# A change to a kernel

A Trainium2 kernel in raw Bass. Each change is traced through the code before it is run; then its result is given, and at the end why.

## The inputs

From the reference program:

~~~python
kernel_name = 'mk_xattn_seq_d2_seqx_r8_3dee25'
~~~

The reference program's inputs, by name, type and shape:

~~~text
x: float32 [2, 512, 128]
ctx_1024: float32 [2, 77, 128]
L0_xattn_ln1_g: float32 [128]
L0_xattn_ln1_b: float32 [128]
L0_xattn_ln2_g: float32 [128]
L0_xattn_ln2_b: float32 [128]
L0_xattn_ln3_g: float32 [128]
L0_xattn_ln3_b: float32 [128]
L0_xattn_a1_wq: float32 [128, 128]
L0_xattn_a1_wk: float32 [128, 128]
L0_xattn_a1_wv: float32 [128, 128]
L0_xattn_a1_wo: float32 [128, 128]
L0_xattn_a1_bo: float32 [128]
L0_xattn_a2_wq: float32 [128, 128]
L0_xattn_a2_wk: float32 [128, 128]
L0_xattn_a2_wv: float32 [128, 128]
L0_xattn_a2_wo: float32 [128, 128]
L0_xattn_a2_bo: float32 [128]
L0_xattn_ff_w1: float32 [128, 1024]
L0_xattn_ff_b1: float32 [1024]
L0_xattn_ff_w2: float32 [512, 128]
L0_xattn_ff_b2: float32 [128]
L0_xattn_d_q1: float32 [1]
L0_xattn_d_k1: float32 [1]
L0_xattn_d_v1: float32 [1]
L0_xattn_d_w1: float32 [1]
L0_xattn_d_q2: float32 [1]
L0_xattn_d_k2: float32 [1]
L0_xattn_d_v2: float32 [1]
L0_xattn_d_w2: float32 [1]
L1_xattn_W_qkv: float32 [128, 384]
L1_xattn_W_self_out: float32 [128, 128]
L1_xattn_W_q: float32 [128, 128]
L1_xattn_W_kv: float32 [128, 256]
L1_xattn_W_cross_out: float32 [128, 128]
L1_xattn_W1: float32 [128, 512]
L1_xattn_b1: float32 [512]
L1_xattn_W2: float32 [512, 128]
L1_xattn_b2: float32 [128]
L1_xattn_ln1_scale: float32 [128]
L1_xattn_ln1_bias: float32 [128]
L1_xattn_ln2_scale: float32 [128]
L1_xattn_ln2_bias: float32 [128]
L1_xattn_ln3_scale: float32 [128]
L1_xattn_ln3_bias: float32 [128]
~~~

## The kernel

This version passes the check below. Parts that the changes do not touch are left out, as marked.

~~~python
import struct
from contextlib import ExitStack
import concourse.bass as bass
from concourse import mybir
F32 = mybir.dt.float32
BF16 = mybir.dt.bfloat16
FP16 = mybir.dt.float16
ALU = mybir.AluOpType
ACT = mybir.ActivationFunctionType
AX = mybir.AxisListType
P = 128
B, N, M = 2, 512, 77
H, DH = 16, 8
NB = N // P
F1 = 1024
F2 = 512
NC = F2 // P
VE = DH + 1
SCALE = float(DH) ** -0.5
EPS0, EPS1 = 1e-5, 1e-6
RND = 1.5 * 2.0 ** 23
H16 = 1024.0
BIG = 1.0e30
PARTS = 3
DATA = PARTS * PARTS * DH
ROWS = DATA + PARTS
assert ROWS <= P
G4 = 4
ONES2 = struct.unpack("<f", struct.pack("<HH", 0x3F80, 0x3F80))[0]
HW = 5 * N // 2
KOFF = [0, N, 2 * N, N + 384]
# ... lines 32 to 38 stand in the diff
            "L1_xattn_ln3_scale", "L1_xattn_ln3_bias"]
VROWS = len(LN_NAMES) + F1 // P + F2 // P
COL_B1_0 = len(LN_NAMES)
COL_B1_1 = COL_B1_0 + F1 // P
SCALARS = ["L0_xattn_d_q1", "L0_xattn_d_k1", "L0_xattn_d_v1", "L0_xattn_d_w1",
           "L0_xattn_d_q2", "L0_xattn_d_k2", "L0_xattn_d_v2", "L0_xattn_d_w2"]
SQUARE = ["L0_xattn_a1_wq", "L0_xattn_a1_wk", "L0_xattn_a1_wv", "L0_xattn_a1_wo",
          "L0_xattn_a2_wq", "L0_xattn_a2_wk", "L0_xattn_a2_wv", "L0_xattn_a2_wo",
          "L1_xattn_W_self_out", "L1_xattn_W_q", "L1_xattn_W_cross_out"]
BIASES = ["L0_xattn_a1_bo", "L0_xattn_a2_bo", "L0_xattn_ff_b2", "L1_xattn_b2"]
def build(nc, ins, out):
    ctx = ExitStack()
    with ctx:
        def sb(name, shape, dt=F32):
            return ctx.enter_context(nc.sbuf_tensor(name, shape, dt))
        def sem(name):
            return ctx.enter_context(nc.semaphore(name))
        x = sb("x", [P, B * NB, P])
# ... lines 57 to 68 left out
        headmask = sb("headmask", [P, H])
        headmask4 = sb("headmask4", [P, G4])
        ones_k = sb("ones_k", [PARTS, N], BF16)
        ones_row = sb("ones_row", [1, P])
        scal_row = sb("scal_row", [1, 8])
        scal = sb("scal", [P, 8])
        rscal = sb("rscal", [P, 8])
        lgs = sb("lgs", [P, 2])
        ods = sb("ods", [P, 2])
        vrows = sb("vrows", [VROWS, P])
        cols = sb("cols", [P, VROWS])
        wsq = {n: sb("w_" + n, [P, P]) for n in SQUARE}
        wqkv = sb("wqkv", [P, 3 * P])
        wkv = sb("wkv", [P, 2 * P])
        bias_bc = {n: sb("bc_" + n, [P, P]) for n in BIASES}
        ffw1 = sb("ffw1", [P, F1])
        ffw2 = sb("ffw2", [P, NC, P])
        w1 = sb("w1", [P, F2])
        w2 = sb("w2", [P, NC, P])
        ctx_tok = sb("ctx_tok", [M, B, P])
        ctxT = sb("ctxT", [P, B * M])
        qt = sb("qt", [P, N])
        qt2 = sb("qt2", [P, N])
# ... lines 92 to 102 stand in the diff
        pexp = arena[:, 0:8 * N].rearrange("p (r j q n) -> p r j q n", r=2, j=2, q=2)
        kscaled = arena[:, 8 * N:9 * N]
        psums = sb("psums", [P, 2, 2])
        rsum = sb("rsum", [P, 2, 2])
        prec = sb("prec", [P, 2, 2])
        nmax = sb("nmax", [P, 2, 2])
        share = sb("share", [P, 6 * N])
        p16 = share[:, 0:4 * N].bitcast(FP16).rearrange("p (r j q n) -> p r j q n", r=2, j=2, q=2)
        pT = share[:, 4 * N:6 * N].bitcast(BF16).rearrange("p (j q k n) -> p j q k n", j=2, q=2, k=NB)
        otok = sb("otok", [P, B, N])
        oT = xhat[:].rearrange("p n d -> p (n d)")
        k2T = sb("k2T", [P, B * M], BF16)
        k2bd = sb("k2bd", [P, B, G4, M], BF16)
        v2i = sb("v2i", [M, B, P], BF16)
        kT1 = sb("kT1", [P, B * M])
        k1bd = sb("k1bd", [P, B, G4, M])
        v1x = sb("v1x", [M, B * H * VE + 32])
        xs, xp0, xp1, xn0, xn1 = (arena[:, k * H * M:(k + 1) * H * M].rearrange("p (h m) -> p h m", h=H)
# ... lines 121 to 130 left out
        qp, kp = ([t[:, (3 * w) * N // 2:(3 * w + 3) * N // 2].bitcast(BF16).rearrange("p (t n) -> p t n", t=PARTS)
# ... lines 132 to 137 left out
        nmp = sb("nmp", [P, NB, PARTS, H], BF16)
        nmT = sb("nmT", [PARTS * H, N], BF16)
        pt1 = arena[:].rearrange("p (r g n) -> p r g n", r=2, g=GH)
        gact = sb("gact", [P, 2, N])
        gg = arena[:, GH * HW:GH * HW + NC * B * N].rearrange("p (c n) -> p c n", c=NC)
        ps = ctx.enter_context(nc.psum_tensor("ps", [P, 8, N], F32))
        scr_i = nc.dram_tensor("scr_i", [B, 1 + PARTS, P, N], BF16, kind="Internal").ap()
        scr_q = nc.dram_tensor("scr_q", [B, PARTS, P, N], BF16, kind="Internal").ap()
        scr_k = nc.dram_tensor("scr_k", [B, 2 * PARTS - 1, P, N], BF16, kind="Internal").ap()
        scr_m = nc.dram_tensor("scr_m", [B, PARTS * H, N], BF16, kind="Internal").ap()
        ld = {n: sem("ld_" + n) for n in ["x0", "x1", "ln1", "rows", "scal", "w_a1", "w_ctx", "w_a2", "wo", "ctx",
                                          "bias", "ff", "l1a", "l1b"]}
        k_ident, k_head, k_rest, k_ids = (sem("k_" + n) for n in ["ident", "head", "rest", "ids"])
        consts_dve = sem("consts_dve")
        cols_ps = sem("cols_ps")
        cols_all = sem("cols_all")
        ln_chain, ln_var, ln_rstd, ln_xhat, ln_T, ln_out = (sem("ln_" + n) for n in
                                                            ["chain", "var", "rstd", "xhat", "T", "out"])
# ... lines 156 to 164 stand in the diff
        c_ready, c_kv1, c_bd = (sem("c_" + n) for n in ["ready", "kv1", "bd"])
        bias_in = sem("bias_in")
        ctx_T = sem("ctx_T")
        ctx_Ts = sem("ctx_Ts")
        x_scores, x_max, x_sub, x_exp, x_chain, x_norm, x_16, x_T, x_evac, x_pv = (sem("x_" + n) for n in
            ["scores", "max", "sub", "exp", "chain", "norm", "16", "T", "evac", "pv"])
        y_scores, y_max, y_sub, y_exp, y_T, y_evac, y_pv, y_ox, y_oT, y_rec, y_norm = (sem("y_" + n) for n in
            ["scores", "max", "sub", "exp", "T", "evac", "pv", "ox", "oT", "rec", "norm"])
        f_mm, f_act, f_mul, f_out, g_mm, g_act, g_out = (sem("f_" + n) for n in
            ["mm", "act", "mul", "out", "mm1", "act1", "out1"])
        s_hi, s_r, s_mid, s_lo, s_v, s_ones, y_q, s_w = (sem("s_" + n) for n in
            ["hi", "r", "mid", "lo", "v", "ones", "yq", "w"])
        k_ones = sem("k_ones")
        k_head4 = sem("k_head4")
        s_scr, k_scr = ([sem(n + str(b)) for b in range(B)] for n in ["s_scr", "k_scr"])
        s_stk = {n + str(b): sem("s_stk_" + n + str(b)) for n in "qk" for b in range(B)}
        m_scores, m_max, m_chain, m_parts, m_T, m_Ts, m_scr, m_row = (sem("m_" + n) for n in
            ["scores", "max", "chain", "parts", "T", "Ts", "scr", "row"])
        p_scores, p_exp, p_pv, p_ox, p_T, p_rec, p_norm = (sem("p_" + n) for n in
            ["scores", "exp", "pv", "ox", "T", "rec", "norm"])
        stored = sem("stored")
        block = ctx.enter_context(nc.Block())
        def tok(b):
            return slice(NB * b, NB * b + NB)
        def feat(b):
            return slice(N * b, N * b + N)
# ... lines 191 to 197 left out
            return 4 * b, 4 * b + 1
        def after_attention(g):
            return [1, 2, 4, 5][g // B]
        def bank16(k):
            return ps[:, k, :].bitcast(FP16)
        @block.sync
        def _(sp):
            xv = ins["x"].rearrange("b (n p) d -> p (b n) d", p=P)
            def row(n, r):
                return sp.dma_start(vrows[r:r + 1, :], ins[n].rearrange("(a n) -> a n", a=1))
            sp.dma_start(x[:, tok(0), :], xv[:, tok(0), :]).then_inc(ld["x0"], 16)
            for r in range(2):
                row(LN_NAMES[r], r).then_inc(ld["ln1"], 16)
            sp.dma_start(x[:, tok(1), :], xv[:, tok(1), :]).then_inc(ld["x1"], 16)
            for n in ["L0_xattn_a1_wq", "L0_xattn_a1_wk", "L0_xattn_a1_wv"]:
                sp.dma_start(wsq[n][:], ins[n]).then_inc(ld["w_a1"], 16)
            sp.dma_start(ctx_tok[:], ins["ctx_1024"].rearrange("b m d -> m b d")).then_inc(ld["ctx"], 16)
# ... lines 215 to 220 stand in the diff
                .then_inc(ld["rows"], 16)
            sp.dma_start(vrows[COL_B1_1:VROWS, :], ins["L1_xattn_b1"].rearrange("(a n) -> a n", n=P))\
                .then_inc(ld["rows"], 16)
            for n in BIASES:
                sp.dma_start(bias_bc[n][:], ins[n].partition_broadcast(P)).then_inc(ld["bias"], 16)
            for n in ["L0_xattn_a1_wo", "L0_xattn_a2_wo"]:
                sp.dma_start(wsq[n][:], ins[n]).then_inc(ld["wo"], 16)
            sp.dma_start(wsq["L0_xattn_a2_wq"][:], ins["L0_xattn_a2_wq"]).then_inc(ld["w_a2"], 16)
            sp.dma_start(ffw1[:], ins["L0_xattn_ff_w1"]).then_inc(ld["ff"], 16)
            sp.dma_start(ffw2[:], ins["L0_xattn_ff_w2"].rearrange("(c p) n -> p c n", p=P)).then_inc(ld["ff"], 16)
            sp.dma_start(wqkv[:], ins["L1_xattn_W_qkv"]).then_inc(ld["l1a"], 16)
            for n in ["L1_xattn_W_self_out", "L1_xattn_W_q", "L1_xattn_W_cross_out"]:
# ... lines 233 to 250 stand in the diff
                sp.wait_ge(s_lo, 2 * b + 1)
                sp.dma_start(scr_q[b].rearrange("t p n -> p t n"), qp[b]).then_inc(s_scr[b], 16)
                sp.wait_ge(s_lo, 2 * b + 2)
                sp.dma_start(scr_k[b, 0:PARTS].rearrange("t p n -> p t n"), kp[b]).then_inc(k_scr[b], 16)
                sp.dma_start(scr_k[b, PARTS:].rearrange("t p n -> p t n"), kp[b][:, 0:PARTS - 1, :])\
                    .then_inc(k_scr[b], 16)
                sp.wait_ge(s_scr[b], 16)
                for u in range(PARTS):
                    at = PARTS * u * DH
                    sp.dma_start(q_st[at:at + PARTS * DH, b * H * N:(b + 1) * H * N],
                                 scr_q[b].rearrange("t (d h) n -> (t d) (h n)", d=DH)).then_inc(s_stk["q%d" % b], 16)
                sp.wait_ge(k_scr[b], 32)
                sp.wait_ge(a_pv, 2 * B * H)
                for u in range(PARTS):
                    at = PARTS * u * DH
                    sp.dma_start(k_st[at:at + PARTS * DH, b * H * N:(b + 1) * H * N],
                                 scr_k[b, u:u + PARTS].rearrange("t (d h) n -> (t d) (h n)", d=DH))\
                        .then_inc(s_stk["k%d" % b], 16)
            sp.wait_ge(k_ones, 1)
            sp.dma_start(k_st[DATA:ROWS, :].rearrange("t (h n) -> t h n", n=N),
                         ones_k[:].unsqueeze(1).to_broadcast([PARTS, B * H, N])).then_inc(s_ones, 16)
            for b in range(B):
                sp.wait_ge(m_Ts, b + 1)
                sp.dma_start(scr_m[b], nmT[:]).then_inc(m_scr, 16)
                sp.wait_ge(m_scr, 16 * (b + 1))
                sp.dma_start(q_st[DATA:ROWS, b * H * N:(b + 1) * H * N].rearrange("t (h n) -> t h n", h=H),
                             scr_m[b].rearrange("(t h) n -> t h n", t=PARTS)).then_inc(m_row, 16)
            for b in range(B):
                sp.wait_ge(res_ready, 5 * B + b + 1)
                sp.dma_start(out[b].rearrange("(n p) d -> p n d", p=P), x[:, tok(b), :]).then_inc(stored, 16)
            sp.wait_ge(stored, 16 * B)
        @block.gpsimd
        def _(pool):
            pool.memset(ident[:], 0.0).then_inc(k_ident, 1)
            pool.memset(neghalf[:], -0.5).then_inc(k_ident, 1)
            pool.memset(ones_row[:], 1.0).then_inc(k_ident, 1)
# ... lines 287 to 292 stand in the diff
            pool.wait_ge(k_ident, 4)
            corner = ident[0:32, 0:32].rearrange("r (g d) -> r g d", g=G4)
            for p in range(PARTS):
                pool.tensor_copy(place_q[:].rearrange("r (g c) -> r g c", g=G4)[:, :, DH * p:DH * p + DH], corner)\
                    .then_inc(i_place, 1)
            pool.tensor_copy(place_k[:, PARTS * DH:].rearrange("r (g c) -> r g c", g=G4)[:, :, 0:DH], corner)\
                .then_inc(i_place, 1)
            pool.memset(headmask[:], 1.0).then_inc(k_head, 1)
            pool.wait_ge(k_head, 1)
            pool.affine_select(out=headmask[:], in_=headmask[:], compare_op=ALU.is_ge, fill=0.0, base=0,
                               pattern=[[-DH, H]], channel_multiplier=1).then_inc(k_head, 1)
            pool.wait_ge(k_head, 2)
            pool.affine_select(out=headmask[:], in_=headmask[:], compare_op=ALU.is_ge, fill=0.0, base=DH - 1,
                               pattern=[[DH, H]], channel_multiplier=-1).then_inc(k_head, 1)
            def rstd_of(g):
                b = g % B
                pool.wait_ge(ln_var, g + 1)
                pool.tensor_tensor(rstd[:, tok(b)], vareps[:, tok(b)], neghalf[:], ALU.pow).then_inc(ln_rstd, 1)
            def quantise(i, r, j):
# ... lines 312 to 316 left out
                for q in range(2):
                    w = pool.tensor_scalar(p16[:, r, j, q, :], pexp[:, r, j, q, :], prec[:, j, q:q + 1], H16,
                                           ALU.mult, ALU.add)
# ... lines 320 to 323 left out
            def l1_constants():
# ... lines 325 to 327 left out
                pool.affine_select(out=mask_qk[:], in_=mask_qk[:], compare_op=ALU.is_ge, fill=-BIG, base=0,
                                   pattern=[[-1, P]], channel_multiplier=1).then_inc(k_rest, 1)
                pool.affine_select(out=mask_kq[:], in_=mask_kq[:], compare_op=ALU.is_ge, fill=-BIG, base=0,
# ... lines 331 to 333 left out
            def block_diagonal(src, dst):
                for b in range(B):
                    pool.tensor_tensor(dst[:, b], src[:, b * M:(b + 1) * M].unsqueeze(1).to_broadcast([P, G4, M]),
                                       headmask4[:].unsqueeze(2).to_broadcast([P, G4, M]), ALU.mult).then_inc(c_bd, 1)
# ... lines 338 to 340 left out
            def quantise_heads(first, last):
                with pool.Fori(first, last) as k:
# ... lines 343 to 346 left out
            pool.wait_ge(k_head4, 1)
# ... lines 348 to 356 left out
            def normalise(v, r):
# ... lines 358 to 361 left out
                pool.tensor_tensor(xnr[r], xpr[r], xrec[:, r, :].unsqueeze(2).to_broadcast([P, H, M]), ALU.mult)\
# ... lines 363 to 373 left out
            pool.tensor_copy(wqk.rearrange("p (w d h) -> p w d h", w=2, d=DH),
                             wqkv[:, 0:2 * P].rearrange("p (w h d) -> p w d h", w=2, d=DH)).then_inc(s_w, 1)
# ... lines 376 to 382 left out
        def _(act):
            for k, n in enumerate(SCALARS):
                act.dma_start(scal_row[0:1, k:k + 1], ins[n].rearrange("(a n) -> a n", a=1)).then_inc(ld["scal"], 16)
            def norm_out(g):
# ... lines 387 to 390 left out
                nc.scalar.activation(nT[:, feat(b)], ps[:, glue_banks(s, b)[0], :], ACT.Identity,
                                     bias=cols[:, 2 * s + 1:2 * s + 2], scale=cols[:, 2 * s:2 * s + 1])\
                    .then_inc(ln_out, 1)
            def out_T(g):
# ... lines 395 to 397 left out
                nc.scalar.activation(oT[:, feat(b)], ps[:, bank, :], ACT.Copy).then_inc(o_Ts, 1)
            def integers(n, dst, rows=P, width=N):
                act.wait_ge(qclip, n)
                nc.scalar.activation(dst, qt2[0:rows, 0:width], ACT.Copy, bias=-RND).then_inc(q_int, 1)
            act.wait_ge(k_ident, 4)
            nc.scalar.activation(ident16[:], ident[:], ACT.Copy).then_inc(k_ids, 1)
            nc.scalar.activation(identb[:], ident[:], ACT.Copy).then_inc(k_ids, 1)
            norm_out(0)
            def key_part(n, b):
                if n == 0:
                    act.wait_ge(q_int, 3 * b + 1)
                    nc.scalar.activation(kparts[:, b, 0, :], kscaled, ACT.Copy).then_inc(i_hi, 1)
                else:
                    act.wait_ge(i_r, b + 1)
                    nc.scalar.activation(kparts[:, b, 1, :], kscaled, ACT.Copy).then_inc(i_mid, 1)
            key_part(0, 0)
            integers(2, qi[:, feat(0)])
# ... lines 415 to 420 stand in the diff
                nc.scalar.activation(ctxT[:], ps[:, 7, 0:B * M], ACT.Copy).then_inc(ctx_Ts, 1)
            def kv1_copies():
                act.wait_ge(cols_all, 1)
                nc.scalar.activation(cols[:, 2:VROWS], ps[:, 7, 162:160 + VROWS], ACT.Copy).then_inc(c_kv1, 1)
                nc.scalar.activation(kT1[:], ps[:, 7, 0:B * M], ACT.Copy).then_inc(c_kv1, 1)
                act.wait_ge(k_rest, 1)
                nc.scalar.activation(v1x[:, 0:B * H * VE].rearrange("m (r e) -> m r e", e=VE)[:, :, 0:DH],
                                     ps[0:M, 7, 256:512].rearrange("m (r e) -> m r e", e=DH), ACT.Copy)\
                    .then_inc(c_kv1, 1)
            def scaled(i, j):
                u = 2 * i + j
                act.wait_ge(a_rec, u + 1)
                if not (isinstance(i, int) and i < 1):
                    act.wait_ge(a_quant, u - 1)
                nc.scalar.activation(prec[:, j, :], rsum[:, j, :], ACT.Copy, scale=rscal[:, 3:4]).then_inc(a_scaled, 1)
            def exps(i, r, j):
                u = 2 * i + j
# ... lines 438 to 449 left out
            def exp_scores(first, last):
                with act.Fori(first, last) as k:
                    for r in range(2):
                        exp_head(2 * k + r, r)
            for i in range(H):
# ... lines 455 to 467 left out
                if i == 12:
                    integers(7, k2T[:], width=B * M)
                    integers(8, v2i[:].rearrange("m b n -> m (b n)"), rows=M, width=B * P)
# ... lines 471 to 480 left out
            def cross_exp(v, r):
# ... lines 482 to 484 left out
                nc.scalar.activation(xpr[r], xs, ACT.Exp, scale=lgs[:, 1:2]).then_inc(x_exp, 1)
            def cross_16(v, r):
# ... lines 487 to 489 left out
                nc.scalar.activation(x16[:], xnr[r], ACT.Copy, bias=H16).then_inc(x_16, 1)
# ... lines 491 to 519 left out
            for b in range(B):
                norm_out(6 + b)
                for w, dst in enumerate([qp[b], kp[b]]):
                    act.wait_ge(proj_done, 8 + 3 * b + w + 1)
                    nc.scalar.activation(dst[:, 0, :], ps[:, 4 * b + 1 + w, :], ACT.Copy).then_inc(s_hi, 1)
                for w, dst in enumerate([qp[b], kp[b]]):
                    act.wait_ge(s_r, 2 * b + w + 1)
                    nc.scalar.activation(dst[:, 1, :], res[:, w, :], ACT.Copy).then_inc(s_mid, 1)
            def shift_rows(b):
# ... lines 529 to 531 left out
                nc.scalar.activation(nmT[:], ps[0:PARTS * H, 0, :].bitcast(BF16)[:, 0:N], ACT.Copy).then_inc(m_Ts, 1)
            def exp_T(i, g, group, r):
# ... lines 534 to 536 left out
                nc.scalar.activation(pt1[:, r, g, 0:N], ps[:, 2, :], ACT.Exp, scale=SCALE).then_inc(p_exp, 1)
                act.wait_ge(p_scores, 3 * i + 2)
                nc.scalar.activation(pt1[:, r, g, N:2 * N], ps[:, 3, :], ACT.Exp, scale=SCALE).then_inc(p_exp, 1)
                act.wait_ge(p_scores, 3 * i + 3)
                nc.scalar.activation(pt1[:, r, g, 2 * N:HW], ps[:, 4, 0:N // 2], ACT.Exp, scale=SCALE)\
                    .then_inc(p_exp, 1)
            def copy_out(group, r):
# ... lines 544 to 546 left out
                nc.scalar.activation(ox[:], ps[:, 5 + r, :], ACT.Copy).then_inc(p_ox, 1)
            def exp_heads(group, r, first=0, last=GH):
                for g in range(first, last):
# ... lines 550 to 552 left out
            def copy_q(b):
                act.wait_ge(proj_done, 14 + b + 1)
                nc.scalar.activation(gact[:, b, :], ps[:, glue_banks(4, b)[1], :], ACT.Copy).then_inc(y_q, 1)
# ... lines 556 to 561 left out
            exp_heads(3, 1, first=1)
# ... lines 563 to 565 left out
            exp_heads(5, 1, first=2)
            exp_heads(6, 0, last=3)
            norm_out(8)
            exp_heads(6, 0, first=3)
            exp_heads(7, 1, last=1)
            copy_q(0)
            exp_heads(7, 1, first=1)
            copy_out(2 * GH - 1, 1)
            out_T(5)
            def cross1_exp(v, r):
# ... lines 576 to 578 left out
                nc.scalar.activation(xpr[r], xs, ACT.Exp, scale=SCALE).then_inc(y_exp, 1)
            def cross1_copy(v):
                if not (isinstance(v, int) and v == 0):
                    act.wait_ge(y_pv, v)
                for k in range(4):
                    act.wait_ge(y_T, 4 * v + k + 1)
                    nc.scalar.activation(xpT1[:, GH * k * P:GH * (k + 1) * P], ps[0:M, 4 + k % 2, :], ACT.Copy)\
                        .then_inc(y_evac, 1)
            def cross1_ox(v):
# ... lines 588 to 590 left out
                nc.scalar.activation(ox[:], ps[:, 6, :], ACT.Copy).then_inc(y_ox, 1)
# ... lines 592 to 622 left out
        def _(pe):
            mm = nc.tensor.matmul
# ... lines 625 to 631 left out
            def project(b, bank, w):
                return mm(ps[:, bank, :], w, nT[:, feat(b)], start=True, stop=True)
            def project_tok(b, bank, w):
                for n in range(NB):
                    t = mm(ps[:, bank, n * P:(n + 1) * P], nT[:, N * b + n * P:N * b + (n + 1) * P], w,
# ... lines 637 to 650 left out
            def out_proj(g, w):
# ... lines 652 to 654 left out
                for n in range(NB):
                    t = mm(ps[:, bank, n * P:(n + 1) * P], oT[:, N * b + n * P:N * b + (n + 1) * P], w,
# ... lines 657 to 663 left out
            mm(ps[:, 6, 0:8], ones_row[:], scal_row[:], start=True, stop=True).then_inc(cols_ps, 1)
# ... lines 665 to 669 left out
            def prepare(u):
# ... lines 671 to 687 left out
                if u == 23:
                    pe.wait_ge(ld["w_ctx"], 48)
                    pe.wait_ge(ctx_Ts, 1)
                    mm(ps[:, 7, 0:B * M], wsq["L0_xattn_a2_wk"][:], ctxT[:], start=True, stop=True)
                    for b in range(B):
                        t = mm(ps[0:M, 7, 256 + b * P:256 + (b + 1) * P], ctxT[:, b * M:(b + 1) * M],
                               wsq["L0_xattn_a2_wv"][:], start=True, stop=True)
                    t.then_inc(c_ready, 1)
                if u == 28:
                    pe.wait_ge(qchain, 8)
                    pe.wait_ge(ld["rows"], 16 * len(LN_NAMES))
                    pe.transpose(ps[:, 7, 160:160 + VROWS], vrows[:], ident[0:VROWS, 0:VROWS])
                    mm(ps[:, 7, 0:B * M], wkv[:, 0:P], ctxT[:], start=True, stop=True)
                    for b in range(B):
                        t = mm(ps[0:M, 7, 256 + b * P:256 + (b + 1) * P], ctxT[:, b * M:(b + 1) * M],
                               wkv[:, P:2 * P], start=True, stop=True)
                    t.then_inc(cols_all, 1)
            def scores(u):
                i, j = u // 2, u % 2
                b, h = i // H, i % H
                t, g = h // G4, h % G4
                if u == 2 * G4:
# ... lines 710 to 721 stand in the diff
                if u >= 2:
                    pe.wait_ge(a_evac, u - 1)
                for _ in range(FILL_UNIT):
                    mm(ps[:, 4 + j, :], vi[:, 0:P], vi[:, feat(0)], start=True, stop=True)
                pe.wait_ge(a_quant, u + 1)
                for q in range(2):
                    for k in range(NB):
                        at = (q * NB + k) * P
                        t = pe.transpose(bank16(4 + j)[:, at:at + P], p16[:, i % 2, j, q, k * P:(k + 1) * P],
                                         ident16[:])
                t.then_inc(a_T, 1)
            def pv(u):
                i, j = u // 2, u % 2
                b, h = i // H, i % H
                pe.wait_ge(a_evac, u + 1)
                for q in range(2):
                    for k in range(NB):
                        at = (2 * j + q) * P + h * DH
                        w = (NB * b + k) * P + h * DH
                        t = mm(ps[:, 6 + b, at:at + DH], pT[:, j, q, k, :], vi[:, w:w + DH],
                               start=(k == 0), stop=(k == NB - 1))
                t.then_inc(a_pv, 1)
            pe.wait_ge(i_place, 6)
            pe.wait_ge(q_int, 2)
            pe.wait_ge(consts_dve, 1)
            mm(ps[:, 4, :], place_q[:], qi[0:32, feat(0)], start=True, stop=True).then_inc(i_ps, 1)
            pe.wait_ge(i_lo, 1)
            for p in range(PARTS):
                t = mm(ps[:, 5, :], place_k[:, DH * (PARTS - p):DH * (PARTS - p) + P], kparts[0:32, 0, p, :],
                       start=(p == 0), stop=(p == PARTS - 1))
            t.then_inc(i_ps, 1)
            pe.wait_ge(k_ids, 2)
            pe.wait_ge(i_q0, 1)
            pe.wait_ge(i_k0, 1)
# ... lines 756 to 759 left out
            def cross_scores(v):
                if v:
                    pe.wait_ge(x_sub, v)
                for k in range(4):
                    rows = slice(32 * k, 32 * k + 32)
                    t = mm(ps[:, k, 0:GH * M], qi[rows, v * P:(v + 1) * P], k2bd[rows, v // NB], start=True, stop=True)
# ... lines 766 to 773 left out
            def cross_pv(v):
                pe.wait_ge(x_evac, v + 1)
                for h in range(H):
                    at = (v % NB) * P + h * DH
                    t = mm(ps[:, 6 + v // NB, at:at + DH], xpT[:, h * P:(h + 1) * P],
                           v2i[:, v // NB, h * DH:(h + 1) * DH], start=True, stop=True)
# ... lines 780 to 832 left out
            def first_product(b, chunks):
                pe.wait_ge(ln_out, 4 + b + 1)
                for c in chunks:
# ... lines 836 to 838 left out
                    mm(ps[:, 4 * b + 2 * (c % 2), :], ffw1[:, F2 + c * P:F2 + (c + 1) * P], nT[:, feat(b)],
                       start=True, stop=True)
                    mm(ps[:, 4 * b + 2 * (c % 2) + 1, :], ffw1[:, c * P:(c + 1) * P], nT[:, feat(b)],
                       start=True, stop=True).then_inc(f_mm, 1)
            def second_product(b, w):
                for n in range(NB):
                    for c in range(NC):
                        t = mm(ps[:, 4 * b, n * P:(n + 1) * P], gg[:, c, N * b + n * P:N * b + (n + 1) * P], w[:, c, :],
# ... lines 847 to 869 left out
            def max_scores(i, blocks):
                for q in blocks:
                    n = (q + 1) * P
                    bank, ring = (q, NB) if i < H + AHEAD else (q % 2, 2)
                    if NB * i + q >= ring:
                        pe.wait_ge(m_max, NB * i + q + 1 - ring)
                    mm(ps[:, bank, 0:n], q_st[0:DATA, i * N + q * P:i * N + n], k_st[0:DATA, i * N:i * N + n],
                       start=True, stop=False)
                    mm(ps[:, bank, q * P:n], identb[:], mask_qk[:], start=False, stop=True).then_inc(m_scores, 1)
            def shift_T(b):
                pe.wait_ge(m_parts, b + 1)
                for q in range(NB):
                    t = pe.transpose(ps[0:PARTS * H, 0, :].bitcast(BF16)[:, q * P:(q + 1) * P],
                                     nmp[:, q].rearrange("p t h -> p (t h)"), identb[:])
                t.then_inc(m_T, 1)
            def project_q(b):
                pe.wait_ge(ln_out, 8 + b + 1)
                project(b, glue_banks(4, b)[1], wsq["L1_xattn_W_q"][:]).then_inc(proj_done, 1)
            def scores_T(i, blocks):
                for k in blocks:
                    n = N - k * P
                    if k < 3 and i:
# ... lines 892 to 898 stand in the diff
            def pv1(group, blocks):
                b, r = group // GH, group % 2
                for k in blocks:
                    if k == 0:
                        pe.wait_ge(p_exp, 3 * GH * (group + 1))
                        if group >= 2:
                            pe.wait_ge(p_ox, group - 1)
                    for g in range(GH):
                        w = (NB * b + k) * H * VE + ((group % GH) * GH + g) * VE
                        t = mm(ps[32 * g:32 * g + 32, 5 + r, k * P:N], v1[:, w:w + 32],
                               pt1[:, r, g, KOFF[k]:KOFF[k] + N - k * P],
                               start=(k == 0), stop=(k == NB - 1), skip_group_check=True)
                if NB - 1 in blocks:
                    t.then_inc(p_pv, 1)
            def out_T1(group):
                pe.wait_ge(p_ox, group + 1)
                if group:
# ... lines 916 to 919 left out
            def keep_busy(n):
                for _ in range(n):
                    mm(ps[:, 4, :], vi[:, 0:P], qi[:, feat(0)], start=True, stop=True)
# ... lines 923 to 926 left out
            pe.wait_ge(s_stk["q0"], 16 * PARTS)
            pe.wait_ge(s_stk["k0"], 16 * PARTS)
# ... lines 929 to 932 left out
            pe.wait_ge(s_stk["q1"], 16 * PARTS)
            pe.wait_ge(s_stk["k1"], 16 * PARTS)
# ... lines 935 to 968 left out
            def cross1_scores(v):
                if v:
                    pe.wait_ge(y_sub, v)
                for k in range(4):
                    rows = slice(32 * k, 32 * k + 32)
                    t = mm(ps[:, k, 0:GH * M], gact[rows, v // NB, (v % NB) * P:(v % NB + 1) * P],
                           k1bd[rows, v // NB], start=True, stop=True)
# ... lines 976 to 984 left out
            def cross1_pv(v):
# ... lines 986 to 988 left out
                for k in range(4):
                    for g in range(GH):
                        h = 4 * k + g
                        w = ((v // NB) * H + h) * VE
                        t = mm(ps[32 * g:32 * g + 32, 6, k * P:(k + 1) * P], v1x[:, w:w + 32],
# ... lines 994 to 1031 left out
            def first_product1(b):
                pe.wait_ge(ln_out, 10 + b + 1)
                for c in range(NC):
                    mm(ps[:, 4 * b + c, :], w1[:, c * P:(c + 1) * P], nT[:, feat(b)], start=True, stop=True)\
# ... lines 1036 to 1047 left out
        def _(dve):
            quantisations = [0]
            ts, tt = nc.vector.tensor_scalar, nc.vector.tensor_tensor
            sv = scal[:].rearrange("p (l k) -> p k l", l=2)
            def constants():
# ... lines 1053 to 1056 left out
                nc.vector.scalar_tensor_tensor(out=lgs[:], in0=sv[:, 0, :], scalar=SCALE, in1=sv[:, 1, :],
                                               op0=ALU.mult, op1=ALU.mult).then_inc(consts_dve, 1)
                tt(ods[:], sv[:, 2, :], sv[:, 3, :], ALU.mult).then_inc(consts_dve, 1)
                dve.wait_ge(consts_dve, 5)
            def norm_stats(g, eps):
# ... lines 1062 to 1074 left out
                ts(vareps[:, tok(b)], mv[:, tok(b), 1], eps, None, ALU.add).then_inc(ln_var, 1)
            def norm_apply(g):
                b = g % B
                dve.wait_ge(ln_rstd, g + 1)
                for n in range(NB):
                    k = NB * b + n
                    t = ts(xhat[:, k, :], x[:, k, :], mv[:, k, 0:1], rstd[:, k:k + 1], ALU.subtract, ALU.mult)
                t.then_inc(ln_xhat, 1)
            def quantise(src, r, rows, n):
                if quantisations[0]:
                    dve.wait_ge(qclip, quantisations[0])
                ts(qt[0:rows, 0:n], src, r, RND, ALU.mult, ALU.add).then_inc(qchain, 1)
                dve.wait_ge(qchain, quantisations[0] + 1)
                if quantisations[0]:
                    dve.wait_ge(q_int, quantisations[0])
                ts(qt2[0:rows, 0:n], qt[0:rows, 0:n], RND - 128.0, RND + 127.0, ALU.max, ALU.min).then_inc(qclip, 1)
                quantisations[0] += 1
            def residual(b, bank_view):
                return tt(x[:, tok(b), :], bank_view, x[:, tok(b), :], ALU.add).then_inc(res_ready, 1)
            def add_bias(b, name, norms, count):
                dve.wait_ge(ln_xhat, norms)
# ... lines 1096 to 1101 stand in the diff
            norm_apply(0)
            norm_stats(1, EPS0)
            constants()
            norm_apply(1)
            def project_quantise(n, bank, column):
                dve.wait_ge(proj_done, n)
                quantise(ps[:, bank, :], rscal[:, column:column + 1], P, N)
            def key_scaled(b):
                dve.wait_ge(qclip, 3 * b + 1)
                if b:
                    dve.wait_ge(i_lo, 1)
                ts(kscaled, qt2[:], RND, lgs[:, 0:1], ALU.subtract, ALU.mult).then_inc(q_int, 1)
            def key_rest(b):
                dve.wait_ge(i_hi, b + 1)
                tt(kscaled, kscaled, kparts[:, b, 0, :], ALU.subtract).then_inc(i_r, 1)
            def key_low(b):
                dve.wait_ge(i_mid, b + 1)
                tt(kparts[:, b, 2, :], kscaled, kparts[:, b, 1, :], ALU.subtract).then_inc(i_lo, 1)
            project_quantise(1, 1, 1)
            key_scaled(0)
            project_quantise(2, 2, 0)
# ... lines 1123 to 1137 stand in the diff
                    .then_inc(a_max, 1)
            def row_rec(i, j):
                dve.wait_ge(a_exp, 4 * i + 2 * j + 2)
                if not (isinstance(i, int) and i == 0):
                    dve.wait_ge(a_scaled, 2 * i + j - 1)
                nc.vector.reciprocal(rsum[:, j, :], psums[:, j, :]).then_inc(a_rec, 1)
            def evacuate(i, j):
                dve.wait_ge(a_T, 2 * i + j + 1)
                if not (isinstance(i, int) and i == 0):
                    dve.wait_ge(a_pv, 2 * i + j - 1)
                ts(pT[:, j], bank16(4 + j), H16, 255.0, ALU.subtract, ALU.min).then_inc(a_evac, 1)
            def step(i, full=True):
                row_max(i, 0)
                row_rec(i - 1, 1)
                if full:
                    evacuate(i - 2, 0)
                row_max(i, 1)
                row_rec(i, 0)
                if full:
# ... lines 1157 to 1162 stand in the diff
                if i == 3:
                    project_quantise(4, 7, 1)
                    key_scaled(1)
                if i == 5:
                    key_rest(1)
                if i == 6:
                    project_quantise(5, 7, 0)
                if i == 7:
                    key_low(1)
                if i == 8:
                    project_quantise(6, 7, 2)
                if i == 10:
                    dve.wait_ge(ld["bias"], 16 * len(BIASES))
                    add_bias(0, BIASES[0], 1, 1)
                if i == 12:
                    quantise_context()
                if i == 14:
                    add_bias(1, BIASES[0], 2, 2)
            def steps(first, last):
                with dve.Fori(first, last) as i:
                    step(i)
            def output0(b, stage):
                ts(otok[:, b, :], ps[:, 6 + b, :], ods[:, stage:stage + 1], None, ALU.mult).then_inc(o_tok, 1)
# ... lines 1186 to 1208 left out
            def bc(t):
                return t[:].rearrange("p (k h) -> p k h", k=4).unsqueeze(3).to_broadcast([P, 4, 4, M])
            def shifted(v, scores_sem, max_sem, exp_sem, sub_sem):
                dve.wait_ge(scores_sem, v + 1)
                nc.vector.tensor_reduce(xmax[:].rearrange("p (k h) -> p k h", k=4), s_view, AX.X, ALU.max)\
# ... lines 1214 to 1218 left out
            def cross_rec(v, r):
                dve.wait_ge(x_exp, v + 1)
                nc.vector.tensor_reduce(xsum[:], xpr[r], AX.X, ALU.add).then_inc(x_chain, 1)
                dve.wait_ge(x_chain, 3 * v + 1)
                ts(xtmp[:], xsum[:], scal[:, 7:8], None, ALU.mult).then_inc(x_chain, 1)
# ... lines 1224 to 1227 left out
            def cross_evac(v):
# ... lines 1229 to 1231 left out
                ts(xpT.rearrange("m (k n) -> m k n", k=2), ps[0:M, 4:6, :].bitcast(FP16), H16, 255.0,
# ... lines 1233 to 1264 left out
            def gate(b, c):
                dve.wait_ge(f_act, NC * b + c + 1)
                nc.vector.scalar_tensor_tensor(out=gg[:, c, feat(b)], in0=ps[:, 4 * b + 2 * (c % 2) + 1, :],
                                               scalar=cols[:, COL_B1_0 + c:COL_B1_0 + c + 1],
                                               in1=gact[:, c % 2, :], op0=ALU.add, op1=ALU.mult).then_inc(f_mul, 1)
            def split(b):
                for w, dst in enumerate([qp[b], kp[b]]):
# ... lines 1272 to 1274 left out
                    tt(res[:, w, :], ps[:, 4 * b + 1 + w, :], dst[:, 0, :], ALU.subtract).then_inc(s_r, 1)
                for w, dst in enumerate([qp[b], kp[b]]):
                    dve.wait_ge(s_mid, 2 * b + w + 1)
                    tt(dst[:, 2, :], res[:, w, :], dst[:, 1, :], ALU.subtract).then_inc(s_lo, 1)
                dve.wait_ge(proj_done, 8 + 3 * b + 3)
                dve.wait_ge(k_rest, 6)
                nc.vector.tensor_copy(v1[:, NB * H * VE * b:NB * H * VE * (b + 1)]
                                      .rearrange("p (r e) -> p r e", e=VE)[:, :, 0:DH],
                                      ps[:, 4 * b + 3, :].rearrange("p (r e) -> p r e", e=DH)).then_inc(s_v, 1)
# ... lines 1284 to 1307 left out
            def max1(i, b, banks):
                for q in range(NB):
                    dve.wait_ge(m_scores, NB * i + q + 1)
                    nc.vector.tensor_reduce(nmflat[:, bass.ds(i + (NB - 1) * H * b + H * q, 1)],
                                            ps[:, q % banks, 0:(q + 1) * P], AX.X, ALU.max, negate=True)\
                        .then_inc(m_max, 1)
            def shift_parts(b):
                src = nm[:, b].rearrange("p (q h) -> p q h", q=NB)
# ... lines 1316 to 1319 left out
                nc.vector.tensor_copy(nmp[:, :, 0, :], src).then_inc(m_chain, 1)
                dve.wait_ge(m_chain, 3 * b + 1)
                tt(r, src, nmp[:, :, 0, :], ALU.subtract).then_inc(m_chain, 1)
# ... lines 1323 to 1328 left out
            def group_out(group, b):
                dve.wait_ge(p_T, group + 1)
                nc.vector.reciprocal(grec4, o4[:, :, :, DH]).then_inc(p_rec, 1)
                dve.wait_ge(p_rec, group + 1)
                dst = otok[:, b, :].rearrange("p (q r) -> p q r", q=NB)
                at = (group - b * GH) * GH * DH
                tt(dst[:, :, bass.ds(at, GH * DH)].rearrange("p q (g e) -> p q g e", e=DH), o4[:, :, :, 0:DH],
                   grec4.unsqueeze(3).to_broadcast([P, NB, GH, DH]), ALU.mult).then_inc(p_norm, 1)
# ... lines 1337 to 1357 left out
            def cross1_out(v):
                dve.wait_ge(y_oT, v + 1)
                nc.vector.reciprocal(grec4, o4[:, :, :, DH]).then_inc(y_rec, 1)
                dve.wait_ge(y_rec, v + 1)
                tt(oflat[:, bass.ds(v * P, P)].rearrange("p (k g e) -> p k g e", k=4, e=DH), o4[:, :, :, 0:DH],
                   grec4.unsqueeze(3).to_broadcast([P, 4, GH, DH]), ALU.mult).then_inc(y_norm, 1)
# ... lines 1364 to 1411 left out
~~~

## The check

Each version is built for the chip and then run in the instruction-level simulator with its race detector on. The run must end, and the outputs must be finite and agree with the reference within bounds. A version can fail by a data race, a semaphore race, a deadlock, NaN or inf, wrong values, a read of memory that it has not written, or a refusal by the build. The simulator fills memory that was never written with NaN and refuses most reads of bytes that still belong to an earlier tile.

## Change 1, to the kernel above

~~~diff
--- before.py
+++ after.py
@@ -32,7 +32,7 @@
 AHEAD = 5
 FILL0 = 12
 FILL = 3
-FILL_UNIT = 2
+FILL_UNIT = 1
 GH = 4
 LN_NAMES = ["L0_xattn_ln1_g", "L0_xattn_ln1_b", "L0_xattn_ln2_g", "L0_xattn_ln2_b", "L0_xattn_ln3_g", "L0_xattn_ln3_b",
             "L1_xattn_ln1_scale", "L1_xattn_ln1_bias", "L1_xattn_ln2_scale", "L1_xattn_ln2_bias",
@@ -92,11 +92,13 @@
         wqk = qt2[:, 0:2 * P]
         qi = sb("qi", [P, B * N], BF16)
         vi = sb("vi", [P, B * NB * P], BF16)
-        q_st = sb("q_st", [ROWS, B * H * N], BF16)
+        q_st = sb("q_st", [P, B * H * N], BF16)
         k_st = sb("k_st", [P, B * H * N], BF16)
-        q4, k4 = (k_st[:, w * B * G4 * N:(w + 1) * B * G4 * N].rearrange("p (b t n) -> p b t n", b=B, t=G4)
-                  for w in range(2))
-        kparts = k_st[:, 2 * B * G4 * N:2 * B * G4 * N + B * PARTS * N].rearrange("p (b t n) -> p b t n", b=B, t=PARTS)
+        k_z = k_st[:].rearrange("p (b t g n) -> p b t g n", b=B, t=G4, g=G4)
+        q4 = q_st[:, 0:B * G4 * N].rearrange("p (b t n) -> p b t n", b=B, t=G4)
+        kparts = q_st[:, B * G4 * N:B * (G4 + PARTS) * N].rearrange("p (b t n) -> p b t n", b=B, t=PARTS)
+        zeros = sb("zeros", [P, N], BF16)
+        groupmask = sb("groupmask", [P, G4])
         place_q = sb("place_q", [32, P], BF16)
         place_k = sb("place_k", [32, P + PARTS * DH], BF16)
         arena = sb("arena", [P, 2 * GH * HW])
@@ -156,9 +158,9 @@
         res_ready = sem("res_ready")
         proj_done = sem("proj_done")
         qchain, qclip, q_int = (sem(n) for n in ["qchain", "qclip", "q_int"])
-        i_hi, i_r, i_mid, i_lo, i_place, i_ps, i_q0, i_k0 = (sem("i_" + n) for n in
-            ["hi", "r", "mid", "lo", "place", "ps", "q0", "k0"])
-        i_scr, i_stk = ([sem(n + str(b)) for b in range(B)] for n in ["i_scr", "i_stk"])
+        i_hi, i_r, i_mid, i_lo, i_place, i_ps, i_q0, i_k0, i_k1, i_zeros = (sem("i_" + n) for n in
+            ["hi", "r", "mid", "lo", "place", "ps", "q0", "k0", "k1", "zeros"])
+        i_scr, i_stk, i_fill = ([sem(n + str(b)) for b in range(B)] for n in ["i_scr", "i_stk", "i_fill"])
         a_scores, a_max, a_exp, a_rec, a_scaled, a_quant, a_T, a_evac, a_pv = (sem("a_" + n) for n in
             ["scores", "max", "exp", "rec", "scaled", "quant", "T", "evac", "pv"])
         o_tok, o_T, o_Ts, o_wo = (sem("o_" + n) for n in ["tok", "T", "Ts", "wo"])
@@ -215,6 +217,14 @@
             for n in ["L0_xattn_a2_wk", "L0_xattn_a2_wv"]:
                 sp.dma_start(wsq[n][:], ins[n]).then_inc(ld["w_ctx"], 16)
             sp.dma_start(wkv[:], ins["L1_xattn_W_kv"]).then_inc(ld["w_ctx"], 16)
+            def fill(b):
+                first = 1 - b
+                n = G4 - first
+                sp.dma_start(q4[:, b, first:, :], zeros[:].unsqueeze(1).to_broadcast([P, n, N])).then_inc(i_fill[b], 16)
+                sp.dma_start(k_st[:, (b * G4 + first) * G4 * N:(b + 1) * H * N].rearrange("p (h n) -> p h n", n=N),
+                             zeros[:].unsqueeze(1).to_broadcast([P, n * G4, N])).then_inc(i_fill[b], 16)
+            sp.wait_ge(i_zeros, 1)
+            fill(0)
             for r in range(2, len(LN_NAMES)):
                 row(LN_NAMES[r], r).then_inc(ld["rows"], 16)
             sp.dma_start(vrows[COL_B1_0:COL_B1_1, :], ins["L0_xattn_ff_b1"].rearrange("(a n) -> a n", n=P))\
@@ -233,18 +243,20 @@
                 sp.dma_start(wsq[n][:], ins[n]).then_inc(ld["l1a"], 16)
             sp.dma_start(w1[:], ins["L1_xattn_W1"]).then_inc(ld["l1b"], 16)
             sp.dma_start(w2[:], ins["L1_xattn_W2"].rearrange("(c p) n -> p c n", p=P)).then_inc(ld["l1b"], 16)
+            fill(1)
             for b in range(B):
                 first = 1 - b
                 sp.wait_ge(q_int, [2, 5][b])
                 sp.dma_start(scr_i[b, 0], qi[:, feat(b)]).then_inc(i_scr[b], 16)
                 sp.wait_ge(i_lo, b + 1)
                 sp.dma_start(scr_i[b, 1:].rearrange("t p n -> p t n"), kparts[:, b]).then_inc(i_scr[b], 16)
+                sp.wait_ge(i_fill[b], 32)
                 sp.wait_ge(i_scr[b], 32)
                 for g in range(G4):
                     for p in range(PARTS):
                         at = 32 * g + DH * p
-                        for dst, src in ((q4, 0), (k4, 1 + p)):
-                            sp.dma_start(dst[at:at + DH, b, first:, :],
+                        for dst, src in ((q4[at:at + DH, b, first:, :], 0), (k_z[at:at + DH, b, first:, g, :], 1 + p)):
+                            sp.dma_start(dst,
                                          scr_i[b, src].rearrange("(t g d) n -> g d t n", t=G4, g=G4)[g, :, first:, :])\
                                 .then_inc(i_stk[b], 16)
             for b in range(B):
@@ -287,6 +299,7 @@
             pool.wait_ge(k_ident, 3)
             pool.affine_select(out=ident[:], in_=ident[:], compare_op=ALU.not_equal, fill=1.0, base=0,
                                pattern=[[-1, P]], channel_multiplier=1).then_inc(k_ident, 1)
+            pool.memset(zeros[:].bitcast(F32), 0.0).then_inc(i_zeros, 1)
             pool.memset(place_q[:], 0.0).then_inc(i_place, 1)
             pool.memset(place_k[:], 0.0).then_inc(i_place, 1)
             pool.wait_ge(i_place, 2)
@@ -415,6 +428,9 @@
             key_part(1, 0)
             act.wait_ge(i_ps, 1)
             nc.scalar.activation(q4[:, 0, 0, :], ps[:, 4, :], ACT.Copy).then_inc(i_q0, 1)
+            act.wait_ge(i_ps, 2)
+            act.wait_ge(k_head4, 2)
+            nc.scalar.activation(k_z[:, 0, 0, 1, :], ps[:, 5, :], ACT.Copy, scale=groupmask[:, 1:2]).then_inc(i_k1, 1)
             integers(3, vi[:, feat(0)])
             def context_copy():
                 act.wait_ge(ctx_T, 1)
@@ -710,12 +726,17 @@
                     pe.wait_ge(i_stk[0], 2 * 16 * G4 * PARTS)
                 elif u == 2 * H:
                     pe.wait_ge(i_stk[1], 2 * 16 * G4 * PARTS)
-                rows = slice(32 * g, 32 * g + PARTS * DH)
+                if u == 2:
+                    pe.wait_ge(i_k1, 1)
+                if u == 4:
+                    pe.wait_ge(i_k0, 2)
+                if u == 5:
+                    pe.wait_ge(i_k0, 3)
                 for q in range(2):
                     if u >= 2:
                         pe.wait_ge(a_exp, 2 * u + q - 3)
                     at = (2 * j + q) * P
-                    mm(ps[:, 2 * j + q, :], q4[rows, b, t, at:at + P], k4[rows, b, t, :],
+                    mm(ps[:, 2 * j + q, :], q4[:, b, t, at:at + P], k_z[:, b, t, g, :],
                        start=True, stop=True).then_inc(a_scores, 1)
             def transposes(u):
                 i, j = u // 2, u % 2
@@ -892,7 +913,7 @@
                         pe.wait_ge(p_exp, 3 * i - 2 + k)
                     bank, at = [(2, 0), (3, 0), (4, 0), (3, N - P)][k]
                     mm(ps[:, bank, at:at + n], k_st[0:ROWS, i * N + k * P:i * N + (k + 1) * P],
-                       q_st[:, i * N + k * P:(i + 1) * N], start=True, stop=False)
+                       q_st[0:ROWS, i * N + k * P:(i + 1) * N], start=True, stop=False)
                     t = mm(ps[:, bank, at:at + P], identb[:], mask_kq[:], start=False, stop=True)
                     if k != 1:
                         t.then_inc(p_scores, 1)
@@ -1096,6 +1117,11 @@
                 bc = bias_bc[name][:].unsqueeze(1).to_broadcast([P, NB, P])
                 tt(x[:, tok(b), :], x[:, tok(b), :], bc, ALU.add).then_inc(bias_in, 1)
                 dve.wait_ge(bias_in, count)
+            dve.wait_ge(k_head, 3)
+            nc.vector.tensor_reduce(headmask4[:], headmask[:].rearrange("p (k j) -> p j k", j=G4), AX.X, ALU.add)\
+                .then_inc(k_head4, 1)
+            nc.vector.tensor_reduce(groupmask[:], headmask[:].rearrange("p (g j) -> p g j", g=G4), AX.X, ALU.add)\
+                .then_inc(k_head4, 1)
             norm_stats(0, EPS0)
             dve.wait_ge(cols_ps, 1)
             nc.vector.tensor_copy(cols[:, 0:2], ps[:, 5, 0:2]).then_inc(consts_dve, 1)
@@ -1123,15 +1149,16 @@
             key_rest(0)
             project_quantise(3, 3, 2)
             key_low(0)
+            def first_keys(g):
+                ts(k_z[:, 0, 0, g, :], ps[:, 5, :], groupmask[:, g:g + 1], None, ALU.mult).then_inc(i_k0, 1)
             dve.wait_ge(i_ps, 2)
-            nc.vector.tensor_copy(k4[:, 0, 0, :], ps[:, 5, :]).then_inc(i_k0, 1)
+            dve.wait_ge(k_head4, 2)
+            first_keys(0)
+            first_keys(2)
             def quantise_context():
                 dve.wait_ge(c_ready, 1)
                 quantise(ps[:, 7, 0:B * M], rscal[:, 5:6], P, B * M)
                 quantise(ps[0:M, 7, 256:512], rscal[0:M, 6:7], M, B * P)
-            dve.wait_ge(k_head, 3)
-            nc.vector.tensor_reduce(headmask4[:], headmask[:].rearrange("p (k j) -> p j k", j=G4), AX.X, ALU.add)\
-                .then_inc(k_head4, 1)
             def row_max(i, j):
                 dve.wait_ge(a_scores, 4 * i + 2 * j + 2)
                 nc.vector.tensor_reduce(nmax[:, j, :], ps[:, 2 * j:2 * j + 2, :], AX.X, ALU.max, negate=True)\
@@ -1157,6 +1184,7 @@
                     evacuate(i - 2, 1)
             row_max(0, 0)
             row_max(0, 1)
+            first_keys(3)
             row_rec(0, 0)
             for i in range(1, H):
                 step(i, i > 1)
~~~

### Trace

1. The diff in order.
 - `FILL_UNIT` goes 2 to 1: fewer filler matmuls into banks 4/5.
 - `q_st` grows to P rows. `q4` and `kparts` move from `k_st` into `q_st`, and `k4` becomes `k_z` over all of `k_st`. New: `zeros`, `groupmask`.
 - New semaphores `i_k1`, `i_zeros`, `i_fill[b]`.
 - sync: `fill(0)` early, `fill(1)` after the weight loads, an `i_fill` wait, stacking into `k_z`.
 - pool: memset of `zeros`.
 - ACT: copy of bank 5 into group 1.
 - PE: waits at u = 2, 4, 5, and a 128-row contraction.
 - `scores_T` slices `q_st[0:ROWS]`.
 - DVE: head reductions move to the front, second one added; `first_keys(0)`, `(2)`, later `(3)`.

2. Layout. B·H·N = 16384 bf16 elements. `q4` takes `q_st` 0:4096 and `kparts` takes 4096:7168, so they are disjoint. `k_z` is 2·4·4·512 = 16384, all of `k_st`. Per-partition growth is 1024 bytes for `zeros` plus the small `groupmask`; rows do not add bytes per partition. The full total cannot be formed from the printed lines.

3. Fills. b=0: first=1, n=3, so `q4[:,0,1:]` and `k_st[:, 2048:8192]`, 12 rows of 512, matching n·G4 = 12. b=1: first=0, `q4[:,1]` and `k_st[:, 8192:16384]`, 16 rows. Each puts 32 on `i_fill[b]`. Could a stacking DMA land before the zeros? The Trainium skill says one queue does not order two DMAs; only the full completion count does. `sp.wait_ge(i_fill[b], 32)` is that full count. The source is ordered by `sp.wait_ge(i_zeros, 1)`, and pool reaches its memset needing only its own `k_ident`, so sync is not stuck there.

4. Stacking. The destination `k_z[at:at+8, b, first:, g, :]` is [8, 4-first, 512], the same as the source slice. There are 4·3·2 = 24 DMAs, 384 in all, and PE waits 2·16·12 = 384. `kparts` for b is read by a DMA counted in `i_scr[b]`, waited at 32.

5. Values. For head 4t+g, `k_z[:, b, t, g]` is non-zero only at rows 32g+8p+d, and `q4` holds q copies there. Other rows multiply zero keys by finite q. Rows 32g+24..31 are zero from the fills, or from the zeroed parts of `place_q` and `place_k` for t=0 of b=0. The output row of part p in bank 5 is 32g+8p+d, as before. All 128 rows of every operand are written, so NaN cannot enter from unwritten rows.

6. `groupmask`: `headmask[p,h]` is 1 where p//8 == h. Summing j of h=4g+j gives 1 where p//32 == g. Multiplying by 1 or 0 is exact, so the bf16 parts survive. ACT `Copy` with a `[P,1]` scale already appears for `prec`; the DVE scalar pointer is ordinary.

7. DVE's early `dve.wait_ge(k_head, 3)`: pool reaches its third `k_head` with waits on `k_ident`, `i_place` and `k_head` only in the printed lines, all pool's own, and before any `rstd_of`. No cycle. `k_head4` now reaches 2; pool's wait for 1 is met by the first reduction, since DVE is in order. ACT and DVE wait for 2 before reading `groupmask`.

8. ACT's wait for `i_ps` 2 now precedes `integers(3)`. `i_ps` 2 needs `i_lo` 1, from `key_low(0)`. DVE gets there past `project_quantise(3,3,2)`, which waits `q_int` 2, given by `key_scaled(0)` and `integers(2)`, and past `i_mid` 1, given by `key_part(1,0)`. `integers(2)` and `key_part(1,0)` are earlier on ACT, and `key_scaled(0)` is earlier on DVE itself. No cycle.

9. PE waits. u=0,1 use g=0: `i_k0` ≥ 1. u=2,3 use g=1: `i_k1`. u=4 uses g=2: `i_k0` ≥ 2. u=6 uses g=3: already waited for 3 at u=5. `first_keys(3)` follows `row_max(0,1)`, which needs only scores(1), so the wait at u=5 can be met. u=8 has `i_stk[0]`.

10. Is bank 5 overwritten before `first_keys(3)` reads it? `transposes(1)` fills bank 5 before waiting on `a_quant`. The loop giving its place is left out (within 780 to 832). DVE does `row_max(2,0)`, needing scores(4), before `evacuate(0,0)`, which fits a lag of four units, so that scores(5) with its `i_k0` 3 precedes `transposes(1)`. The placement of the wait at 5 instead of 6 matches this. With the loop unseen, this is not fully closed.

11. ACT's group 1 copy and DVE's `first_keys(0)` both read bank 5 after `i_ps` 2, with nothing between them. Data is only read, so neither value depends on order. The Trainium skill's PSUM page says ScalarE-read with VectorE-read of one bank and quadrant raises a collision on the chip. So on silicon this is a real hazard. Whether the simulator's detector reports two reads is not shown by any printed line; the check's wording, a PSUM bank conflict among races, leaves it possible. A conventional race needs a write, and none is concurrent here: PE's bank 5 product finished at `i_ps` 2.

12. Reuse in layer 1. `q_st` is overwritten after `s_scr[0]`, without an explicit `a_pv` wait ahead of it. Are all `q4` reads over? `s_scr` needs `s_lo` from DVE, which has passed every row maximum of layer 0, each waiting `a_scores` for both matmuls. The stacking DMAs into `q4` were consumed by PE's `i_stk` waits before those scores. `kparts` reads by PE ended before `i_ps` 2, and for b=1 the DMA read ended at `i_scr[1]`. `k_st` keeps `sp.wait_ge(a_pv, 2 * B * H)`. `kparts[:,1]` never overlaps `q4`.

13. `vi` read by the filler: `transposes(0)` comes, at lag four, after scores(4), which waits `a_exp` 5. ACT increments that after `integers(3)`, so the later position of `integers(3)` is covered.

14. Row slices: `q_st[0:ROWS]` now matches the 75 rows of `k_st[0:ROWS]`; `max_scores` already sliced `0:DATA`.

15. Weighing. Arithmetic, counts, fills and reuse all close. The riskiest new access is the read of bank 5 by both ACT and DVE; for write against read it is closed by `pe.wait_ge(i_k1, 1)` at u=2 and `pe.wait_ge(i_k0, 3)` at u=5, while read against read rests on the detector. The forecast is a pass, with a bank conflict as the main alternative.

Verdict before the run: it passes the check (chance of passing: 72 in 100).

### Result

The version failed with a data race.

~~~text
PsumBankConflict: PSUM bank conflict (core 0): DVE READ(ps) and the earlier Activation READ(ps) both use PSUM bank 5, partitions 0-31, and nothing orders them: the earlier instruction is Activation instruction #16 and engine DVE is only synchronized with Activation instructions through #14.
Prior Instruction I-524 : ACT Activation wait:S[k_head4]>=2 out=[dt.bfloat16@k_st_set+512:[[16384, 128], [1, 512]]] in=[dt.float32@ps_set+2560:[[4096, 128], [1, 512]], 0, dt.float32@groupmask_set+1:[[4, 128], [1, 1]], 0] func=ActivationFunctionType.Copy  update:S[i_k1]++1
Current Instruction I-5146 : DVE TensorScalarPtr wait:S[k_head4]>=2 out=[dt.bfloat16@k_st_set:[[16384, 128], [1, 512]]] in=[dt.float32@ps_set+2560:[[4096, 128], [1, 512]], dt.float32@groupmask_set:[[4, 128], [1, 1]]] op0=AluOpType.mult reverse0=False op1=AluOpType.bypass reverse1=False apply_transpose=False is_tensor_scalar_addr=False is_scalar_tensor_tensor=False is_tensor_tensor_scan=False negate_second_output=False  update:S[i_k0]++1
~~~

## Why change 1 failed

Another version passed the same check. Against the failing version:

~~~diff
--- before.py
+++ after.py
@@ -158,8 +158,8 @@
         res_ready = sem("res_ready")
         proj_done = sem("proj_done")
         qchain, qclip, q_int = (sem(n) for n in ["qchain", "qclip", "q_int"])
-        i_hi, i_r, i_mid, i_lo, i_place, i_ps, i_q0, i_k0, i_k1, i_zeros = (sem("i_" + n) for n in
-            ["hi", "r", "mid", "lo", "place", "ps", "q0", "k0", "k1", "zeros"])
+        i_hi, i_r, i_mid, i_lo, i_place, i_ps, i_q0, i_k0, i_zeros = (sem("i_" + n) for n in
+            ["hi", "r", "mid", "lo", "place", "ps", "q0", "k0", "zeros"])
         i_scr, i_stk, i_fill = ([sem(n + str(b)) for b in range(B)] for n in ["i_scr", "i_stk", "i_fill"])
         a_scores, a_max, a_exp, a_rec, a_scaled, a_quant, a_T, a_evac, a_pv = (sem("a_" + n) for n in
             ["scores", "max", "exp", "rec", "scaled", "quant", "T", "evac", "pv"])
@@ -428,9 +428,6 @@
             key_part(1, 0)
             act.wait_ge(i_ps, 1)
             nc.scalar.activation(q4[:, 0, 0, :], ps[:, 4, :], ACT.Copy).then_inc(i_q0, 1)
-            act.wait_ge(i_ps, 2)
-            act.wait_ge(k_head4, 2)
-            nc.scalar.activation(k_z[:, 0, 0, 1, :], ps[:, 5, :], ACT.Copy, scale=groupmask[:, 1:2]).then_inc(i_k1, 1)
             integers(3, vi[:, feat(0)])
             def context_copy():
                 act.wait_ge(ctx_T, 1)
@@ -726,12 +723,8 @@
                     pe.wait_ge(i_stk[0], 2 * 16 * G4 * PARTS)
                 elif u == 2 * H:
                     pe.wait_ge(i_stk[1], 2 * 16 * G4 * PARTS)
-                if u == 2:
-                    pe.wait_ge(i_k1, 1)
-                if u == 4:
-                    pe.wait_ge(i_k0, 2)
-                if u == 5:
-                    pe.wait_ge(i_k0, 3)
+                if u in (2, 4, 5):
+                    pe.wait_ge(i_k0, u // 2 + 1 + u % 2)
                 for q in range(2):
                     if u >= 2:
                         pe.wait_ge(a_exp, 2 * u + q - 3)
@@ -1154,7 +1147,7 @@
             dve.wait_ge(i_ps, 2)
             dve.wait_ge(k_head4, 2)
             first_keys(0)
-            first_keys(2)
+            first_keys(1)
             def quantise_context():
                 dve.wait_ge(c_ready, 1)
                 quantise(ps[:, 7, 0:B * M], rscal[:, 5:6], P, B * M)
@@ -1184,6 +1177,7 @@
                     evacuate(i - 2, 1)
             row_max(0, 0)
             row_max(0, 1)
+            first_keys(2)
             first_keys(3)
             row_rec(0, 0)
             for i in range(1, H):
~~~

The new ACT line `nc.scalar.activation(k_z[:, 0, 0, 1, :], ps[:, 5, :], ...)` and the DVE call `first_keys(0)` both read all 128 partitions of PSUM bank 5. Both engines wait for the same two things, `i_ps` 2 and `k_head4` 2, and neither waits for the other. The last thing that ties DVE to ACT before this is likely `dve.wait_ge(i_mid, b + 1)` in `key_low(0)`. It covers `key_part(1, 0)` but not the two later ACT copies. That fits the message: ACT instruction #16 is the bank 5 copy (I-524), and DVE is synchronized only through #14. I-5146 writes `k_st_set` at offset 0 with `groupmask_set` at offset 0, so it is `first_keys(0)`.

The deciding rule is in the PSUM skill page and the message enforces it: two engines may not access one bank and quadrant at once, reads against reads included.

The repair deletes the ACT read and lets DVE make all four groups, so queue order on one engine separates the reads. The PE waits become `i_k0` 2, 3 and 4 at u = 2, 4 and 5. This is a cure. In the first passing kernel only DVE's `tensor_copy` read this product out of bank 5.

A chip could be harmed: the page measured this kind of read pair raising `PSUM_COLLISION` with wrong data, and one increment of `i_ps` can release both reads. This kernel's chip behaviour is not run.

The trace in hindsight. Step 11 found the exact pair and then let it go. It says "Data is only read, so neither value depends on order" and "A conventional race needs a write", and leaves the rest to whether the detector reports two reads. The first claim is false for PSUM: the page that the step cites says colliding readers mostly get wrong data. The step also credits the check with wording that it does not have: the check as printed names a data race and never a PSUM bank conflict. The doubt about the detector was therefore fair before the run, but the page's rule counts reads against reads, so the unordered pair was already a fault.

The printed code shows both engines held by `i_ps` 2 and `k_head4` 2, with no `i_k1` wait on DVE and no `i_k0` wait on ACT.

Step 15 repeated the error. It named the pair the riskiest access, set closed write-against-read edges (`pe.wait_ge(i_k1, 1)`, `pe.wait_ge(i_k0, 3)`) against it, and still forecast a pass with the read pair open. Those waits order PE after each reader and do nothing between ACT and DVE.

The recounted totals in steps 3 and 4 (12 and 16 filled rows, 384 on `i_stk`) hold.

To carry over. When a change splits the evacuation of one PSUM bank between ScalarE and VectorE, look for a wait between the two engines themselves. A shared wait on the producing matmul leaves two reads of one bank and quadrant in conflict, by the PSUM page's rule.
